# A change to a kernel

A Trainium2 kernel in raw Bass. Each change is traced through the code before it is run; then its result is given, and at the end why.

## The inputs

From the reference program:

~~~python
kernel_name = 'mk_sandwich_d1_jaxref_r8_2fe901'
~~~

The reference program's inputs, by name, type and shape:

~~~text
L0_attn_x: float32 [1, 2048, 128]
L0_attn_Wq: float32 [128, 128]
L0_attn_Wk: float32 [128, 128]
L0_attn_Wv: float32 [128, 128]
L0_attn_gq: float32 [8]
L0_attn_gk: float32 [8]
L0_attn_Wo: float32 [128, 128]
L0_attn_bo: float32 [128]
L0_attn_ln_w: float32 [128]
L0_attn_ln_b: float32 [128]
L0_ffn_ln_gamma: float32 [128]
L0_ffn_ln_beta: float32 [128]
L0_ffn_router_w: float32 [128, 8]
L0_ffn_gate_up_w: float32 [8, 128, 1024]
L0_ffn_down_w: float32 [8, 512, 128]
L0_ffn_shared_gate_up_w: float32 [128, 256]
L0_ffn_shared_down_w: float32 [128, 128]
~~~

## The kernel

This version passes the check below. Parts that the changes do not touch are left out, as marked.

~~~python
from contextlib import ExitStack
import concourse.bass as bass
from concourse import mybir
P = 128
T = 2048
D = 128
H = 16
HD = D // H
SLOTS = 4
G = 4
NG = H // G
TB = 512
SUB = TB // P
NB = T // TB
ST = T // P
E = 8
F = 512
FC = F // P
NQKV = 3 * D + H
NT = 15
NU = NT + 1
WE = 2 * F + FC * D
GS, DS = 3, 5
ROUNDS = NG * ST
LAG = 3
THRESH, SHARP, EPS, NORM_EPS = 0.29514, 15.0, 1e-5, 1e-12
QK_SCALE = 64.0
RSQRT_MAGIC = 1597463007.0
F32 = mybir.dt.float32
F32R = mybir.dt.float32r
F16 = mybir.dt.float16
BF16 = mybir.dt.bfloat16
I32 = mybir.dt.int32
U32 = mybir.dt.uint32
ALU = mybir.AluOpType
ACT = mybir.ActivationFunctionType
AX_X = mybir.AxisListType.X
LOW_SLOT, HIGH_AGAIN, LOW_AGAIN = (1, 2), (2, 1), (3, 3)
C_ID, C_MA, C_MB, C_IO = 0, P, 2 * P, 3 * P
C_FULL, C_UPTO, C_TILE = C_IO + E, C_IO + E + SUB, C_IO + E + SUB + E * E
V_LNW, V_LNB, V_GAM, V_BET, V_GQ, V_GK, V_BO = 0, 1, 2, 3, 4, 5, 5 + HD
V_GROW, V_BROW = V_BO + D, V_BO + 2 * D
NCONST, NVEC = C_TILE + NT, 5 + HD + 3 * D
K_IDENT, K_UNDER, K_ONES = 0, P, 2 * P
S_X, S_W, S_D, S_HI, S_LO, S_SIG, S_PROD, S_OUT, S_GAM, S_BET, S_RX = range(11)
X_TOP, HID_BITS = 14, 22
OUT_ROUND, TURN_ROUND, ROUTE_ROUND, RANK_ROUND, SHARED_ROUND = 1, 8, 9, 11, 14
SUM_ROUND, FINISH_ROUND = 17, 19
FIRST_UNIT, LAST_UNIT = 22, 57
PROJECT_ROUND = LAST_UNIT + LAG + 1
GATE_ROUNDS = (ST - 1, 2 * ST - 1, 3 * ST - 1, LAST_UNIT + LAG)
MAX_ROUND, BOUND_ROUND, SCALE_ROUND, SPLIT_ROUND = 17, 26, 29, 33
PROLOGUE = [("tokens", 0), ("project", 0), ("square", 0), ("tokens", 1), ("project", 1), ("high", 0),
# ... lines 54 to 56 left out
WIDE_FROM = 9
def score_pair(n):
    return (n - 2 * WIDE_FROM) % 3 if n >= 2 * WIDE_FROM else n % 2
def scores_before(n):
    return max([m + 1 for m in range(max(n - 40, 0), n) if score_pair(m) == score_pair(n)], default=0)
def unit_round(u, part):
    if u == 0:
        return (SHARED_ROUND, FIRST_UNIT - 1, SHARED_ROUND + 1)[part]
    return FIRST_UNIT + (3 * (u - 1) + part) * (LAST_UNIT + 1 - FIRST_UNIT) // (3 * NT)
def build(nc, x, wqkv, vecs, consts, ident16, wo, router, gu, down, out):
    ctx = ExitStack()
    with ctx:
        def sb(name, shape, dt=F32):
            return ctx.enter_context(nc.sbuf_tensor(name, shape, dt))
        def sem(name):
            return ctx.enter_context(nc.semaphore(name))
        const_sb = sb("const_sb", [P, NCONST])
        vec_sb = sb("vec_sb", [P, NVEC])
        id16 = sb("id16", [P, 3 * P], F16)
        wo_sb = sb("wo_sb", [P, NG, D])
        rw_sb = sb("rw_sb", [P, E])
        hid_hi = sb("hid_hi", [P, LAG, TB], F16)
        hid_lo = sb("hid_lo", [P, LAG, TB], F16)
        vg = sb("vg", [P, ST, H, HD])
        qT = sb("qT", [P, NG, TB], F16)
        coll = sb("coll", [P, NG, TB])
        gate_q = sb("gate_q", [P, TB])
# ... lines 84 to 89 left out
        tok = sb("tok", [P, SUB, D])
        xn_hi = sb("xn_hi", [P, TB], F16)
        xn_lo = sb("xn_lo", [P, TB], F16)
        xrow = sb("xrow", [P, SUB, 2 * D], F16)
        xT = sb("xT", [P, 3, 2 * P], F16)
        gu_ring = sb("gu_ring", [P, GS, 4 * F], F16)
        dn_ring = sb("dn_ring", [P, DS, 2 * FC * D], F16)
        gu_shared = sb("gu_shared", [P, 4 * P], F16)
        dn_shared = sb("dn_shared", [P, 2 * D], F16)
        y_tok = sb("y_tok", [P, 2, SUB, D])
        wmax = sb("wmax", [P, 2, E + 1])
# ... lines 101 to 120 left out
        hot = sb("hot", [P, 2, SUB, E])
        mask = sb("mask", [P, SUB, E], F16)
        full = sb("full", [P, E, SUB])
        tiles = sb("tiles", [P, E])
# ... lines 125 to 132 left out
        tilef = sb("tilef", [P, NT])
        tile_e = sb("tile_e", [P, NT], I32)
        work = sb("work", [P, E * WE + 3 * P])
        gate_c = [work[:, n * TB:(n + 1) * TB] for n in (0, 1)]
        prod = [work[:, n * TB:(n + 1) * TB] for n in (2, 3)]
        sg = [work[:, n * TB:(n + 1) * TB] for n in (4, 5)]
        hid = [work[:, n * TB:(n + 1) * TB] for n in (6, 7)]
        x1 = [work[:, n * TB:(n + 1) * TB].rearrange("p (s d) -> p s d", s=SUB) for n in (8, 9)]
        acc, result, xa = [work[:, n * TB:(n + 1) * TB].rearrange("p (s d) -> p s d", s=SUB) for n in (10, 11, 12)]
        xnT = work[:, 13 * TB:14 * TB]
        y_out = work[:, 14 * TB:14 * TB + NT * D].rearrange("p (n d) -> p n d", d=D)
        xg = work[:, 18 * TB:18 * TB + NT * D].bitcast(F16).rearrange("p (n d) -> p n d", d=2 * D)
        def gu_in(e):
            return work[:, e * WE:e * WE + (2 * F if e < E else 2 * P)]
        def down_in(e):
            return work[:, e * WE + 2 * F:(e + 1) * WE] if e < E else work[:, e * WE + 2 * P:e * WE + 3 * P]
        kT = sb("kT", [P, NG, T], F16)
        res = sb("res", [P, 2, G, TB])
        NQK = 2 * SUB * H
        with ExitStack() as pro_ctx:
            def scratch(name, shape, dt=F32):
                return pro_ctx.enter_context(nc.sbuf_tensor(name, shape, dt))
            x_sb = scratch("x_sb", [P, ST, D])
            w_qkv = scratch("w_qkv", [P, NQKV])
            w_scaled = scratch("w_scaled", [P, 2 * D + H])
            lnb_all = scratch("lnb_all", [P, P])
            ssq = scratch("ssq", [P, NQK])
            rn = scratch("rn", [P, NQK])
            rn_t = scratch("rn_t", [P, NQK])
            gk_prod = scratch("gk_prod", [P, H, HD])
            gk_s = scratch("gk_s", [P, SUB * H])
            pwork = scratch("pwork", [P, 12 * TB])
        hT = pwork[:, 0:TB]
        raw = [m.rearrange("p (s n) -> p s n", s=SUB)
               for m in (pwork[:, TB:TB + SUB * NQKV], coll[:].rearrange("p g t -> p (g t)")[:, 0:SUB * NQKV])]
        heads = [m[:, :, 0:2 * D].rearrange("p s (n d) -> p s n d", d=HD) for m in raw]
        q_out = y_tok[:].rearrange("p n s d -> p (n s d)").bitcast(F16).rearrange("p (g t) -> p g t", g=NG)
        sq = pwork[:, 6 * TB:8 * TB].rearrange("p (n d) -> p n d", d=HD)
        split = pwork[:, 8 * TB:12 * TB].bitcast(F16).rearrange(
            "p (w n s d) -> p w n s d", w=2, s=SLOTS, d=HD)
        q_dram = nc.dram_tensor("q_dram", (NB, P, NG, TB), F16).ap()
        gu_dram = nc.dram_tensor("gu_dram", (E, P, 4 * F), F16).ap()
        dn_dram = nc.dram_tensor("dn_dram", (E, P, 2 * FC * D), F16).ap()
        bound_dram = nc.dram_tensor("bound_dram", (P * 3,), F32).ap()
        xs_dram = nc.dram_tensor("xs_dram", (NT * P, 2 * D), F16).ap()
        ys_dram = nc.dram_tensor("ys_dram", (NT * P, D), F32).ap()
        S = ctx.enter_context(nc.psum_tensor("S", [P, G, TB], F32))
        AV = ctx.enter_context(nc.psum_tensor("AV", [P, TB], F32))
        GB = ctx.enter_context(nc.psum_tensor("GB", [P, TB], F32))
        UO = ctx.enter_context(nc.psum_tensor("UO", [P, 2, TB], F32))
        UB, OB = UO[:, 0, :], UO[:, 1, :]
        ident = const_sb[:, C_ID:C_ID + P]
        iota = const_sb[:, C_IO:C_IO + E]
        def col(n):
            return vec_sb[:, n:n + 1]
# ... lines 188 to 196 left out
        bound_ready = sem("bound_ready")
        bound_saved = sem("bound_saved")
        in_bounds = sem("in_bounds")
        scales = sem("scales")
        scaled = sem("scaled")
        weights_split = sem("weights_split")
        weights_saved = [sem(f"weights_saved{n}") for n in range(GS)]
        mask_ready = sem("mask_ready")
        rank_mm = sem("rank_mm")
        slot_ready = sem("slot_ready")
        tile_ready = sem("tile_ready")
        row_ready = sem("row_ready")
        scattered = sem("scattered")
        tiles_in = [sem(f"tiles_in{n}") for n in range(3)]
        tile_mm = sem("tile_mm")
        tile_turned = sem("tile_turned")
        gu_loaded = [sem(f"gu_loaded{n}") for n in range(GS)]
        dn_loaded = [sem(f"dn_loaded{n}") for n in range(DS)]
        y_ready = sem("y_ready")
        y_saved = sem("y_saved")
        y_gathered = sem("y_gathered")
        setup = sem("setup")
        pro = sem("pro")
        h_ready = sem("h_ready")
        hT_mm = sem("hT_mm")
        hT_ready = sem("hT_ready")
        qkv_mm = sem("qkv_mm")
        raw_ready = sem("raw_ready")
        sq_ready = sem("sq_ready")
        unit_ready = sem("unit_ready")
        hi_ready = sem("hi_ready")
        lo_ready = sem("lo_ready")
        repeated = sem("repeated")
        vg_ready = sem("vg_ready")
        qk_tr = sem("qk_tr")
        qk_copied = sem("qk_copied")
        q_saved = sem("q_saved")
# ... lines 234 to 236 left out
        sig_done = sem("sig_done")
        av_mm = sem("av_mm")
        gateb_mm = sem("gateb_mm")
        gateb_copied = sem("gateb_copied")
# ... lines 241 to 247 left out
        twt_ready = sem("twt_ready")
        gate_mm = sem("gate_mm")
        up_mm = sem("up_mm")
        gate_clipped = sem("gate_clipped")
        prod_ready = sem("prod_ready")
        sg_ready = sem("sg_ready")
        hid_ready = sem("hid_ready")
        hid_high = sem("hid_high")
        hid_split = sem("hid_split")
        down_mm = sem("down_mm")
        out_ready = sem("out_ready")
        out_saved = sem("out_saved")
        def late(i):
            return i == NB
        def gate_bank(i, u):
            return S[:, 0, :] if late(i) and u % 2 else GB[:]
        def up_bank(i, u):
            return (S[:, 1, :] if u % 2 else UB) if late(i) else GB[:]
        def shared_bank(i):
            return UB if late(i) else GB[:]
        def y_bank(i, u):
            return ((OB if u % 2 else AV[:]) if late(i) else GB[:])[:, 0:D]
        def tile_bank(i, t):
            return S[:, 2 + t % 2, :].bitcast(F16)[:, 0:2 * P] if late(i) else GB[:].bitcast(F16)[:, (2 + t % 2) * 2 * P:(3 + t % 2) * 2 * P]
        def turned_with(u):
            return (0, 1) if u == 0 else tuple(range(u + 1, min(u + 2, NT)))
        def turned_until(u):
            return min(u + 2, NT)
        def tile_group(t):
            return 0 if t < 2 else 1 if t < 8 else 2
        def scale(n):
            return scl[:, n:n + 1]
        def score_banks(i, k, half):
            pair = score_pair(2 * (i * ROUNDS + k) + half)
            return UO[:] if pair == 2 else S[:, 2 * pair:2 * pair + 2, :]
        def turned_bank(b, n):
            dst = (q_out if b else qT[:]) if n < 2 else kT[:, :, b * TB:(b + 1) * TB]
            return dst[:, 2 * (n % 2):2 * (n % 2) + 2, :], (UB, OB)[n % 2].bitcast(F16).rearrange("p (g t) -> p g t", g=2)
        def rsqrt(link, v, y, t):
            link(nc.vector.tensor_scalar(t.bitcast(I32), v.bitcast(I32), 1, None, ALU.logical_shift_right))
            link(nc.vector.tensor_scalar(y.bitcast(I32), t.bitcast(I32), -1.0, RSQRT_MAGIC, ALU.mult, ALU.add))
            link(nc.vector.tensor_tensor(t, y, y, ALU.mult))
            link(nc.vector.tensor_tensor(t, t, v, ALU.mult))
            link(nc.vector.scalar_tensor_tensor(out=t, in0=t, scalar=-10.0 / 3, in1=t, op0=ALU.add, op1=ALU.mult))
            link(nc.vector.scalar_tensor_tensor(out=y, in0=t, scalar=5.0, in1=y, op0=ALU.add, op1=ALU.mult))
            link(nc.vector.scalar_tensor_tensor(out=t, in0=y, scalar=-0.5 * 0.375 ** 3, in1=y, op0=ALU.mult, op1=ALU.mult))
            link(nc.vector.tensor_tensor(t, t, v, ALU.mult))
            link(nc.vector.scalar_tensor_tensor(out=y, in0=t, scalar=1.5 * 0.375, in1=y, op0=ALU.add, op1=ALU.mult))
        class Steps:
            def __init__(self, eng, s, base):
                self.eng, self.s, self.base, self.n = eng, s, base, 0
            def count(self, ins):
                self.n += 1
                ins.then_inc(self.s, 1)
            def after(self, n):
                self.eng.wait_ge(self.s, self.base + n)
            def __call__(self, ins, alone=False):
                self.count(ins)
                self.eng.wait_ge(self.s, self.base + self.n)
                if alone:
                    self.eng.memset(pause[:], 0.0)
        def wait(eng, s, value):
            if not isinstance(value, int) or value > 0:
                eng.wait_ge(s, value)
        block = ctx.enter_context(nc.Block())
        @block.sync
        def _(sp):
# ... lines 315 to 319 left out
            for e in range(E + 1):
                sp.dma_start(gu_in(e), gu[:, e * 2 * F:e * 2 * F + (2 * F if e < E else 2 * P)]).then_inc(in_weights[e // 3], 16)
                sp.dma_start(down_in(e), down[:, e * FC * D:(e + 1) * FC * D if e < E else e * FC * D + D]).then_inc(in_weights[e // 3], 16)
            sp.wait_ge(cleared, 1)
            sp.dma_start(xs_dram.rearrange("(n p) d -> p n d", p=P),
                         gu_ring[:].rearrange("p n d -> p (n d)")[:, 0:NT * 2 * D].rearrange("p (n d) -> p n d", d=2 * D)).then_inc(xs_cleared, 16)
            for b in range(NB):
                sp.wait_ge(qk_copied, 4 * b + 2)
                sp.dma_start(q_dram[b], q_out if b else qT[:]).then_inc(q_saved, 16)
            def stage(i, g):
                sp.wait_ge(gateb_mm, i * NG + g + 1)
                sp.wait_ge(score_mm, 2 * (i * ROUNDS + (g + 1) * ST))
                sp.dma_start(qT[:, g, :], q_dram[i + 1, :, g, :]).then_inc(q_staged[g], 16)
            def residual(i):
                wait(sp, out_ready, i - 2)
                sp.dma_start(x1[i % 2], x[:, (i - 1) * SUB:i * SUB, :]).then_inc(in_x1, 16)
            def save_weights(e):
                sp.wait_ge(weights_split, e + 1)
                sp.dma_start(gu_dram[e], gu_ring[:, e % GS, :]).then_inc(weights_saved[e % GS], 16)
                sp.dma_start(dn_dram[e], dn_ring[:, e % GS, :]).then_inc(weights_saved[e % GS], 16)
            def load_weights(i, t):
                m = (i - 1) * NT + t
                e = sp.value_load(tile_e[0:1, t:t + 1], min_val=0, max_val=E - 1)
                if m >= GS:
                    n = m - GS
                    sp.wait_ge(up_mm, n // NT * NU + n % NT + 2)
                sp.dma_start(gu_ring[:, m % GS, :], gu_dram[bass.ds(e, 1)].rearrange("o p n -> p (o n)")).then_inc(gu_loaded[m % GS], 16)
                if m >= DS:
                    n = m - DS
                    sp.wait_ge(down_mm, n // NT * NU + n % NT + 2)
                sp.dma_start(dn_ring[:, m % DS, :], dn_dram[bass.ds(e, 1)].rearrange("o p n -> p (o n)")).then_inc(dn_loaded[m % DS], 16)
            def load_tiles(i, n):
                t0, t1 = ((0, 2), (2, 8), (8, NT))[n]
                if n == 0:
                    sp.wait_ge(scattered, i * 2 * SUB * 16)
                    wait(sp, tile_mm, (i - 1) * NT)
                sp.dma_start(xg[:, t0:t1, :], xs_dram[t0 * P:t1 * P, :].rearrange("(n p) d -> p n d", p=P)).then_inc(tiles_in[n], 16)
            def save_y(i, t):
                if t == 0:
                    wait(sp, y_gathered, (i - 1) * 2 * SUB * 16)
                sp.wait_ge(y_ready, (i - 1) * NU + t + 2)
                sp.dma_start(ys_dram[t * P:(t + 1) * P, :], y_out[:, t, :]).then_inc(y_saved, 16)
            def save_result(i):
                sp.wait_ge(out_ready, i)
                sp.dma_start(out[:, (i - 1) * SUB:i * SUB, :], result).then_inc(out_saved, 16)
            def experts(i, attention):
                staged = 0
                sp.wait_ge(tile_ready, i)
                load_weights(i, 0)
# ... lines 369 to 374 left out
                for t in range(2, NT):
                    while attention and (staged + 1) * ST < unit_round(t - 1, 0):
                        stage(i, staged)
                        staged += 1
# ... lines 379 to 397 left out
            stage(0, 3)
            for n in range(GS):
                sp.wait_ge(weights_saved[n], len(range(n, E, GS)) * 32)
            for i in range(1, NB + 1):
                experts(i, i < NB - 1)
# ... lines 403 to 409 left out
        def _(pool):
            nc.gpsimd.memset(gu_ring[:].rearrange("p n d -> p (n d)")[:, 0:NT * 2 * D], 0.0).then_inc(cleared, 1)
            for b in range(NB):
                for done, src, dst in ((hi_ready, (0, 0), HIGH_AGAIN), (lo_ready, LOW_SLOT, LOW_AGAIN)):
# ... lines 414 to 417 left out
            def scatter(i):
                pool.wait_ge(slot_ready, i)
                pool.wait_ge(row_ready, i * 2)
                if i == 1:
                    pool.wait_ge(xs_cleared, 16)
                for n in range(3):
                    wait(pool, tiles_in[n], (i - 1) * 16)
                for n in (0, 1):
                    for j in range(SUB):
                        nc.gpsimd.indirect_dma_start(
                            xs_dram, bass.IndirectOffsetOnAxis(ap=slot[:, i % 2, n * SUB + j:n * SUB + j + 1], axis=0),
                            xrow[:, j, :], None).then_inc(scattered, 16)
            def gather(i):
                pool.wait_ge(y_saved, i * NT * 16)
                if i == 1:
                    pool.wait_ge(q_saved, NB * 16)
                wait(pool, out_ready, i - 1)
                for n in (0, 1):
                    for j in range(SUB):
                        nc.gpsimd.indirect_dma_start(
                            y_tok[:, n, j, :], None, ys_dram,
                            bass.IndirectOffsetOnAxis(ap=slot[:, i % 2, n * SUB + j:n * SUB + j + 1], axis=0)).then_inc(y_gathered, 16)
            for i in range(1, NB + 1):
                if i > 1:
# ... lines 442 to 452 left out
        def _(act):
# ... lines 454 to 457 left out
            def transposed(b):
                act.wait_ge(hT_mm, b + 1)
                wait(act, qkv_mm, b * SUB)
                nc.scalar.activation(hT, UB, ACT.Copy).then_inc(hT_ready, 1)
            def project(b):
                if b >= 2:
                    act.wait_ge(lo_ready, 2 * b - 2)
                for j in range(SUB):
                    act.wait_ge(qkv_mm, b * SUB + j + 1)
                    nc.scalar.activation(raw[b % 2][:, j, :], (GB, OB)[j % 2][:, 0:NQKV], ACT.Copy).then_inc(raw_ready, 1)
            def square(b):
                act.wait_ge(raw_ready, b * SUB + SUB)
                nc.scalar.activation(sq.rearrange("p (s n) d -> p s n d", s=SUB), heads[b % 2], ACT.Square).then_inc(sq_ready, 1)
            def high_parts(b):
                act.wait_ge(unit_ready, b + 1)
                for w in (0, 1):
                    nc.scalar.activation(split[:, w, :, 0, :].rearrange("p (s h) d -> p s h d", s=SUB),
                                         heads[b % 2][:, :, w * H:(w + 1) * H, :], ACT.Copy).then_inc(hi_ready, 1)
            def turn(b):
                for n in range(4):
                    if n == 0 and b >= 2:
                        act.wait_ge(q_saved, b * 16)
                    act.wait_ge(qk_tr, b * 4 + n + 1)
                    nc.scalar.activation(*turned_bank(b, n), ACT.Copy).then_inc(qk_copied, 1)
            def silu(i, c):
                n = (i - 1) * NU + c
                act.wait_ge(gate_clipped, n + 1)
                if c >= 2:
                    act.wait_ge(hid_ready, n - 1)
                nc.scalar.activation(sg[c % 2], gate_c[c % 2], ACT.Sigmoid, scale=scale(S_SIG)).then_inc(sg_ready, 1)
            def tile_copied(i, t):
                act.wait_ge(tile_mm, (i - 1) * NT + t + 1)
                if t >= 3:
                    act.wait_ge(up_mm, (i - 1) * NU + t - 1)
                nc.scalar.activation(xT[:, t % 3, :], tile_bank(i, t), ACT.Copy).then_inc(tile_turned, 1)
            def hidden_high(i, c):
                n = (i - 1) * NU + c
                act.wait_ge(hid_ready, n + 1)
                if c >= LAG:
                    act.wait_ge(down_mm, n - LAG + 1)
                nc.scalar.activation(hid_hi[:, c % LAG], hid[c % 2], ACT.Copy).then_inc(hid_high, 1)
            def top_weights(i):
                act.wait_ge(diff_ready, i)
                nc.scalar.activation(twt[:, i % 2, 0, :], tdiff[:], ACT.Sigmoid, scale=-1.0).then_inc(twt_ready, 1)
                nc.scalar.activation(twt[:, i % 2, 1, :], tdiff[:], ACT.Sigmoid).then_inc(twt_ready, 1)
            def sigmoids(i, k):
                for half in (0, 1):
                    act.wait_ge(score_mm, i * 2 * ROUNDS + 2 * k + half + 1)
                    nc.scalar.activation(
                        res[:, k % 2, 2 * half:2 * half + 2, :].rearrange("p h t -> p (h t)"),
                        score_banks(i, k, half).rearrange("p h t -> p (h t)"), ACT.Sigmoid,
                        bias=-SHARP * THRESH, scale=SHARP / (QK_SCALE * QK_SCALE)).then_inc(sig_done, 1)
            def rounds(i, experts, first=0):
                for k in range(first, ROUNDS):
                    sigmoids(i, k)
                    if experts:
                        if k == ROUTE_ROUND:
                            top_weights(i)
                        for u in range(NU):
                            if unit_round(u, 0) == k:
                                silu(i, u)
# ... lines 519 to 540 left out
        def _(pe):
            pe.wait_ge(in_qkv, 16)
            pe.wait_ge(in_const, 3 * 16)
            def turn_hidden(b, turned):
                pe.wait_ge(h_ready, b * SUB + SUB)
                wait(pe, qk_copied, 4 * turned)
                wait(pe, hT_ready, b)
                for j in range(SUB):
                    mm = nc.tensor.transpose(UB[:, j * P:(j + 1) * P], tok[:, j, :], ident)
                mm.then_inc(hT_mm, 1)
            def project_qkv(b, turned):
                pe.wait_ge(hT_ready, b + 1)
                if b == 0:
                    pe.wait_ge(setup, 4)
                wait(pe, qk_copied, 4 * turned)
                for j in range(SUB):
                    wait(pe, raw_ready, max(b * SUB + j - 1, 0))
                    bank, h, n = (GB, OB)[j % 2], hT[:, j * P:(j + 1) * P], 2 * D + H
                    nc.tensor.matmul(bank[:, 0:n], lnb_all[:], w_qkv[:, 0:n], start=True, stop=False)
                    nc.tensor.matmul(bank[:, 0:n], h, w_scaled[:], start=False, stop=True)
                    nc.tensor.matmul(bank[:, n:NQKV], h, w_qkv[:, n:NQKV], start=True, stop=True).then_inc(qkv_mm, 1)
            def turn_qk(b, projected, tokens):
                pe.wait_ge(raw_ready, projected * SUB)
                pe.wait_ge(hT_ready, tokens)
                pe.wait_ge(hi_ready, b * 2 + 2)
                for n in range(4):
                    pe.wait_ge(lo_ready, b * 2 + n // 2 + 1)
                    pe.wait_ge(repeated, b * 4 + n // 2 + 3)
                    if n >= 2:
                        pe.wait_ge(qk_copied, b * 4 + n - 1)
                    bank = (UB, OB)[n % 2][:].bitcast(F16)
                    for gg in (0, 1):
                        for j in range(SUB):
                            first = j * H + (2 * (n % 2) + gg) * G
                            mm = nc.tensor.transpose(
                                bank[:, gg * TB + j * P:gg * TB + (j + 1) * P],
                                split[:, n // 2, first:first + G, :, :].rearrange("p n s d -> p (n s d)"), id16[:, K_IDENT:K_IDENT + P])
                    mm.then_inc(qk_tr, 1)
            def scores(i, k):
# ... lines 580 to 584 left out
                for j in range(G):
                    if j % 2 == 0:
                        wait(pe, sig_done, scores_before(2 * (i * ROUNDS + k) + j // 2))
                        if (i, k, j) == (0, WIDE_FROM, 0):
                            pe.wait_ge(qk_copied, 4 * NB)
                        banks = score_banks(i, k, j // 2)
                    r = slice(32 * j, 32 * j + 32)
                    mm = nc.tensor.matmul(banks[:, j % 2, :], kT[r, g, s * P:(s + 1) * P], qT[r, g, :], start=True, stop=True)
                    if j % 2 == 1:
                        mm.then_inc(score_mm, 1)
            def values(i, k):
                g, s = k // ST, k % ST
                if s == 0:
                    wait(pe, coll_ready, i * NG + g)
                if i == 0:
                    pe.wait_ge(vg_ready, s // SUB + 1)
                for j in range(G):
                    if j % 2 == 0:
                        pe.wait_ge(sig_done, i * 2 * ROUNDS + 2 * k + j // 2 + 1)
                    mm = nc.tensor.matmul(AV[32 * j:32 * j + HD, :], vg[:, s, G * g + j, :], res[:, k % 2, j, :],
                                          start=s == 0, stop=s == ST - 1)
                mm.then_inc(av_mm, 1)
            def free(readers):
                for s, value in readers:
                    wait(pe, s, value)
            def gate_rows(i, g, readers):
                free(readers)
                if i == 0 and g == 0:
                    pe.wait_ge(setup, 7)
                nc.tensor.matmul(GB[:], gm_a[:], qT[:, g, :], start=True, stop=False)
                nc.tensor.matmul(GB[:], gm_b[:], qT[:, g, :], start=False, stop=True).then_inc(gateb_mm, 1)
            def project_first(i, g, readers):
                if g == 0:
                    free(readers)
                    if i == 0:
                        pe.wait_ge(in_w, 2 * 16)
                pe.wait_ge(coll_ready, i * NG + g + 1)
                for j in range(SUB):
                    nc.tensor.matmul(GB[:, j * D:(j + 1) * D], coll[:, g, j * P:(j + 1) * P], wo_sb[:, g, :],
                                     start=g == 0 and j == 0, stop=False)
            def project_last(i):
                pe.wait_ge(coll_ready, i * NG)
                for j in range(SUB):
                    mm = nc.tensor.matmul(GB[:, j * D:(j + 1) * D], coll[:, NG - 1, j * P:(j + 1) * P], wo_sb[:, NG - 1, :],
                                          start=False, stop=j == SUB - 1)
                mm.then_inc(proj_mm, 1)
            def turn_tokens(i):
                pe.wait_ge(n2_ready, i)
                for j in range(SUB):
                    mm = nc.tensor.transpose(GB[:, j * P:(j + 1) * P], tok[:, j, :], ident)
                mm.then_inc(n2_mm, 1)
            def route(i):
                pe.wait_ge(xn_ready, i * 3 - 2)
                for j in range(SUB):
                    mm = nc.tensor.matmul(GB[:, j * E:(j + 1) * E], xnT[:, j * P:(j + 1) * P], rws[:], start=True, stop=True)
                mm.then_inc(router_mm, 1)
            def rank(i):
                pe.wait_ge(mask_ready, i)
                under, ones = id16[:, K_UNDER:K_UNDER + P], id16[:, K_ONES:K_ONES + P]
                for j in range(SUB):
                    for m in range(j + 1):
                        nc.tensor.matmul(GB[:, j * E:(j + 1) * E], under if m == j else ones, mask[:, m, :], start=m == 0, stop=m == j)
                for m in range(SUB):
                    mm = nc.tensor.matmul(GB[:, SUB * E:(SUB + 1) * E], ones, mask[:, m, :], start=m == 0, stop=m == SUB - 1)
                mm.then_inc(rank_mm, 1)
            def turn_tile(i, t):
                pe.wait_ge(tiles_in[tile_group(t)], i * 16)
                if t >= 2 and late(i):
                    pe.wait_ge(tile_turned, (i - 1) * NT + t - 1)
                for w in (0, 1):
                    mm = nc.tensor.transpose(tile_bank(i, t)[:, w * P:(w + 1) * P], xg[:, t, w * P:(w + 1) * P], id16[:, K_IDENT:K_IDENT + P])
                mm.then_inc(tile_mm, 1)
            def three_passes(bank, w_hi, w_lo, v_hi, v_lo, first=True, last=True):
                for n, (w, v) in enumerate(((w_hi, v_hi), (w_hi, v_lo), (w_lo, v_hi))):
                    mm = nc.tensor.matmul(bank, w, v, start=first and n == 0, stop=last and n == 2)
                return mm
            def expand(bank, u, m, w):
                if u == 0:
                    g = gu_shared[:].rearrange("p (h w n) -> p h w n", h=2, w=2)
                    return three_passes(bank, g[:, 0, w, :], g[:, 1, w, :], xn_hi[:], xn_lo[:])
                g = gu_ring[:, m % GS, :].rearrange("p (h w n) -> p h w n", h=2, w=2)
                v = xT[:, (u - 1) % 3, :]
                for c in range(FC):
                    f = slice(c * P, (c + 1) * P)
                    mm = three_passes(bank[:, f], g[:, 0, w, f], g[:, 1, w, f], v[:, 0:P], v[:, P:2 * P])
                return mm
            def gate(i, u, readers):
                n, m = (i - 1) * NU + u, (i - 1) * NT + u - 1
                free(readers)
                if u == 0:
                    pe.wait_ge(xn_ready, i * 3)
                    pe.wait_ge(weights_split, E + 1)
                else:
                    pe.wait_ge(tile_turned, m + 1)
                    pe.wait_ge(gu_loaded[m % GS], (m // GS + 1) * 16)
                expand(gate_bank(i, u), u, m, 0).then_inc(gate_mm, 1)
                return [(gate_clipped, n + 1)]
            def up(i, u, readers):
                n, m = (i - 1) * NU + u, (i - 1) * NT + u - 1
                free(readers)
                expand(up_bank(i, u), u, m, 1).then_inc(up_mm, 1)
                return [(prod_ready, n + 1)]
            def shared_out(i, readers):
                n = (i - 1) * NU
                free(readers)
                pe.wait_ge(hid_split, n + 1)
                for j in range(SUB):
                    t = slice(j * P, (j + 1) * P)
                    mm = three_passes(shared_bank(i)[:, j * D:(j + 1) * D], hid_hi[:, 0, t], hid_lo[:, 0, t],
                                      dn_shared[:, 0:D], dn_shared[:, D:2 * D])
                mm.then_inc(down_mm, 1)
                return [(y_ready, n + 1)]
            def hidden_out(i, u, readers):
                n, m = (i - 1) * NU + u, (i - 1) * NT + u - 1
                free(readers)
                pe.wait_ge(hid_split, n + 1)
                pe.wait_ge(dn_loaded[m % DS], (m // DS + 1) * 16)
                w = dn_ring[:, m % DS, :].rearrange("p (h c d) -> p h c d", h=2, c=FC)
                for c in range(FC):
                    t = slice(c * P, (c + 1) * P)
                    mm = three_passes(y_bank(i, u), hid_hi[:, u % LAG, t], hid_lo[:, u % LAG, t], w[:, 0, c, :], w[:, 1, c, :],
                                      c == 0, c == FC - 1)
                mm.then_inc(down_mm, 1)
                return [(y_ready, n + 1)]
            def turn_tiles(i, u, readers):
                free(readers)
                for t in turned_with(u):
                    turn_tile(i, t)
                return [(tile_turned, (i - 1) * NT + turned_until(u))]
            def unit_part(i, u, part, readers):
                if part == 0:
                    return gate(i, u, readers)
                if part == 2:
                    return up(i, u, readers)
                read = []
                if u > LAG:
                    read += hidden_out(i, u - LAG, readers)
                if turned_with(u):
                    read += turn_tiles(i, u, [] if u > LAG else readers)
                return read
            def rounds(i, experts, first=0):
                readers = [(gateb_copied, i * NG)] if experts else [(qk_copied, 4 * NB)]
                for k in range(first, ROUNDS):
                    parts = [(u, part) for u in range(NU) for part in (0, 1, 2) if experts and unit_round(u, part) == k]
                    scores(i, k)
                    if experts:
# ... lines 731 to 747 left out
                    elif i > 0:
                        values(i - 1, ROUNDS - 1)
                    if (LAG, 1) in parts[:1]:
                        readers = shared_out(i, readers)
# ... lines 752 to 759 left out
            def late_out(i, u):
                n = (i - 1) * NU + u
                if u == 0:
                    shared_out(i, [(prod_ready, n + LAG)])
                else:
                    hidden_out(i, u, [(y_ready, n - 1)] if u >= 3 else [])
# ... lines 766 to 783 left out
            for i in range(1, NB):
                rounds(i, True)
            values(NB - 1, ROUNDS - 1)
            project_last(NB)
            turn_tokens(NB)
# ... lines 789 to 803 left out
        def _(dve):
# ... lines 805 to 809 left out
            def stats(link, src, first=0, count=SUB):
                for j in range(count):
                    ins = v.bn_stats(bst[:, j, :], src(j))
                    if j < count - 1:
                        link.count(ins)
                    else:
                        link(ins, alone=True)
                aggregate(link, first, count)
            def aggregate(link, first=0, count=SUB):
                for j in range(count):
                    ins = v.bn_aggr(mv[:, first + j, :], bst[:, j, :])
                    if j < count - 1:
                        link.count(ins)
                    else:
                        link(ins)
            def variance(link, out, j0, j1, second):
                e = (1.0 + EPS, EPS * EPS) if second else (1.0, EPS)
                link(v.tensor_scalar(out, mv[:, j0:j1, 1], *e, ALU.mult, ALU.add))
            link = Steps(dve, pro, 0)
            def norms(j0, j1):
                stats(link, lambda j: x_sb[:, j0 + j, :], j0, j1 - j0)
                for n in (0, 1):
                    variance(link, var12[:, n, j0:j1], j0, j1, n)
                rsqrt(link, var12[:, :, j0:j1], fac12[:, :, j0:j1], fac_t[:, :, j0:j1])
                if j0 == 0:
                    dve.wait_ge(in_const, 3 * 16)
                    v.tensor_copy(lnb_all[:], col(V_LNB).to_broadcast([P, P])).then_inc(setup, 1)
                link(v.tensor_tensor(fac2[:, j0:j1], fac12[:, 1, j0:j1], var12[:, 1, j0:j1], ALU.mult))
                link(v.tensor_tensor(fac2[:, j0:j1], fac2[:, j0:j1], fac12[:, 0, j0:j1], ALU.mult))
            def tokens(b):
                wait(dve, hT_mm, b)
                for j in range(b * SUB, (b + 1) * SUB):
                    v.tensor_scalar(tok[:, j % SUB, :], x_sb[:, j, :], mv[:, j, 0:1], fac12[:, 1, j:j + 1],
                                    ALU.subtract, ALU.mult).then_inc(h_ready, 1)
            def set_up():
                dve.wait_ge(in_qkv, 16)
                gk = vec_sb[:, V_GK:V_GK + HD].unsqueeze(1).to_broadcast([P, H, HD])
                link(v.tensor_tensor(gk_prod[:], w_qkv[:, D:2 * D].rearrange("p (h d) -> p h d", d=HD), gk, ALU.mult))
                link(v.tensor_reduce(w_qkv[:, 2 * D:2 * D + H], gk_prod[:], AX_X, ALU.add))
                v.tensor_scalar(w_scaled[:], w_qkv[:, 0:2 * D + H], col(V_LNW), None, ALU.mult).then_inc(setup, 1)
            def gate_weights():
                v.tensor_copy(gq16[:, 0:1], col(V_GQ)).then_inc(setup, 1)
                dve.wait_ge(setup, 5)
                link(v.tensor_tensor(gq_parts[:, 0:1], col(V_GQ), gq16[:, 0:1], ALU.subtract))
                link(v.tensor_copy(gq16[:, 1:2], gq_parts[:, 0:1]))
                link(v.tensor_tensor(gq_parts[:, 1:2], gq_parts[:, 0:1], gq16[:, 1:2], ALU.subtract))
                link(v.tensor_copy(gq16[:, 2:3], gq_parts[:, 1:2]))
                link(v.tensor_copy(gq_parts[:, 2:5], gq16[:, 0:3]))
                link(v.tensor_scalar(gm_t[:], const_sb[:, C_MA:C_MA + P], gq_parts[:, 2:3], None, ALU.mult))
                v.scalar_tensor_tensor(out=gm_a[:], in0=const_sb[:, C_MB:C_MB + P], scalar=gq_parts[:, 3:4], in1=gm_t[:],
                                       op0=ALU.mult, op1=ALU.add).then_inc(setup, 1)
                v.tensor_scalar(gm_b[:], const_sb[:, C_MA:C_MA + P], gq_parts[:, 4:5], None, ALU.mult).then_inc(setup, 1)
# ... lines 862 to 875 left out
            def gated_values(b):
                v.tensor_tensor(vg[:, b * SUB:(b + 1) * SUB, :, :],
                                raw[b % 2][:, :, 2 * D + H:NQKV].rearrange("p s (h d) -> p s h d", d=HD),
                                gk_s[:].rearrange("p (s h) -> p s h", s=SUB).unsqueeze(3).to_broadcast([P, SUB, H, HD]),
                                ALU.mult).then_inc(vg_ready, 1)
            def low_parts(b):
                for w in (0, 1):
                    dve.wait_ge(hi_ready, b * 2 + w + 1)
                    hi, lo = (split[:, w, :, n, :].rearrange("p (s h) d -> p s h d", s=SUB) for n in (0, LOW_SLOT[w]))
                    v.tensor_tensor(lo, heads[b % 2][:, :, w * H:(w + 1) * H, :], hi, ALU.subtract).then_inc(lo_ready, 1)
# ... lines 886 to 901 left out
            def collapse(i, g):
                dve.wait_ge(av_mm, i * ROUNDS + (g + 1) * ST)
                dve.wait_ge(gateb_copied, i * NG + g + 1)
                if g == 0:
                    wait(dve, proj_mm, i)
                v.tensor_tensor(coll[:, g, :], AV[:], gate_q[:], ALU.mult).then_inc(coll_ready, 1)
# ... lines 908 to 939 left out
            def expert_in(i):
                dve.wait_ge(n2_mm, i)
                v.tensor_scalar(xnT, GB[:], scale(S_GAM), scale(S_BET), ALU.mult, ALU.add).then_inc(xn_ready, 1)
            def shared_in(i):
                dve.wait_ge(xn_ready, i * 3 - 2)
                v.tensor_copy(xn_hi[:], xnT).then_inc(xn_ready, 1)
                dve.wait_ge(xn_ready, i * 3 - 1)
                v.tensor_tensor(xn_lo[:], xnT, xn_hi[:], ALU.subtract).then_inc(xn_ready, 1)
            def rows_scaled(i, link):
                rows = [grow[:, n, :].unsqueeze(1).to_broadcast([P, SUB, D]) for n in (0, 1)]
                link(v.tensor_tensor(xa, tok[:], rows[0], ALU.mult))
                link(v.tensor_tensor(xa, xa, rows[1], ALU.add))
            def rows_split(i):
                wait(dve, scattered, (i - 1) * 2 * SUB * 16)
                v.tensor_copy(xrow[:, :, 0:D], xa).then_inc(row_ready, 1)
                dve.wait_ge(row_ready, i * 2 - 1)
                v.tensor_tensor(xrow[:, :, D:2 * D], xa, xrow[:, :, 0:D], ALU.subtract).then_inc(row_ready, 1)
# ... lines 957 to 996 left out
            def hidden(i, u, part):
                n = (i - 1) * NU + u
                if part == 0:
                    dve.wait_ge(gate_mm, n + 1)
                    if u >= 2:
                        dve.wait_ge(sg_ready, n - 1)
                    v.tensor_scalar(gate_c[u % 2], gate_bank(i, u), scale(S_HI), scale(S_LO), ALU.min, ALU.max).then_inc(gate_clipped, 1)
                else:
                    dve.wait_ge(up_mm, n + 1)
                    dve.wait_ge(gate_clipped, n + 1)
                    if u >= 2:
# ... lines 1008 to 1010 left out
            def hidden_low(i, u):
                n = (i - 1) * NU + u
                if not late(i):
                    dve.wait_ge(hid_ready, n + 1)
                    if u >= LAG:
                        dve.wait_ge(down_mm, n - LAG + 1)
                    v.tensor_copy(hid_hi[:, u % LAG], hid[u % 2]).then_inc(hid_high, 1)
                dve.wait_ge(hid_high, n + 1)
                v.tensor_tensor(hid_lo[:, u % LAG], hid[u % 2], hid_hi[:, u % LAG], ALU.subtract).then_inc(hid_split, 1)
            def tile_copied(i, t):
                dve.wait_ge(tile_mm, (i - 1) * NT + max(t + 1, 2))
                if t >= 3:
                    dve.wait_ge(up_mm, (i - 1) * NU + t - 1)
                v.tensor_copy(xT[:, t % 3, :], tile_bank(i, t)).then_inc(tile_turned, 1)
            def outputs(i, u):
                dve.wait_ge(down_mm, (i - 1) * NU + u + 1)
                if u == 0:
                    v.tensor_scalar(acc, shared_bank(i).rearrange("p (s d) -> p s d", s=SUB), scale(S_OUT), None, ALU.mult).then_inc(y_ready, 1)
                    return
                if u == 1:
                    wait(dve, y_saved, (i - 1) * NT * 16)
                v.tensor_scalar(y_out[:, u - 1, :], y_bank(i, u), scale(S_OUT), None, ALU.mult).then_inc(y_ready, 1)
            def drain(i, n):
                if late(i) and n < 2:
                    hidden_low(i, NU - 2 + n)
                outputs(i, NU - LAG + n)
                if not late(i) and n < 2:
                    hidden_low(i, NU - 2 + n)
# ... lines 1039 to 1053 left out
            def weight_max(e):
                if e % 3 == 0:
                    dve.wait_ge(in_weights[e // 3], 3 * 32)
                for n, src in enumerate((gu_in(e), down_in(e))):
                    link.count(v.tensor_reduce(wmax[:, n, e:e + 1], src, AX_X, ALU.max, apply_absolute_value=True))
            def bound_all():
                link.after(link.n)
                link.count(v.tensor_reduce(bound[:, 1:3], wmax[:], AX_X, ALU.max))
                link(v.tensor_reduce(bound[:, 0:1], vec_sb[:, V_GAM:V_BET + 1], AX_X, ALU.add, apply_absolute_value=True))
                v.tensor_scalar(bound[:, 0:1], bound[:, 0:1], 11.32, None, ALU.mult).then_inc(bound_ready, 1)
# ... lines 1064 to 1070 left out
                def col_of(n):
                    return scl[:, n:n + 1]
# ... lines 1073 to 1086 left out
            def split_weights(e):
                if e < E:
# ... lines 1089 to 1091 left out
                    if e >= GS:
                        dve.wait_ge(weights_saved[e % GS], e // GS * 32)
                else:
                    gu_to, dn_to = gu_shared[:], dn_shared[:]
# ... lines 1096 to 1109 left out
            def sum_up(i, link):
                dve.wait_ge(y_gathered, i * 2 * SUB * 16)
                for n in (0, 1):
                    for j in range(SUB):
                        link.count(v.scalar_tensor_tensor(out=acc[:, j, :], in0=y_tok[:, n, j, :], scalar=twt[:, i % 2, n, j:j + 1],
                                                          in1=acc[:, j, :], op0=ALU.mult, op1=ALU.add))
                    link.after(link.n)
                stats(link, lambda j: acc[:, j, :])
            def finish(i, link):
                variance(link, s_var, 0, SUB, False)
                rsqrt(link, s_var, s_fac, s_t)
                for j in range(SUB):
                    link.count(v.tensor_scalar(acc[:, j, :], acc[:, j, :], mv[:, j, 0:1], s_fac[:, j:j + 1],
                                               ALU.subtract, ALU.mult))
                link.after(link.n)
                dve.wait_ge(out_saved, i * 16)
                v.tensor_tensor(result, acc, x1[i % 2], ALU.add).then_inc(out_ready, 1)
            def gates(i, g):
                dve.wait_ge(gateb_mm, i * NG + g + 1)
                wait(dve, coll_ready, i * NG + g)
                v.tensor_scalar(gate_q[:], GB[:], 1.0 / QK_SCALE, None, ALU.mult).then_inc(gateb_copied, 1)
# ... lines 1131 to 1189 left out
def _layout(inputs):
# ... lines 1191 to 1201 left out
    gq = np.tile(a["attn_gq"], P // HD)[:, None]
# ... lines 1203 to 1218 left out
def kernel(**inputs):
# ... lines 1220 to 1225 left out
    for name, a in _layout(inputs).items():
        a = _np.ascontiguousarray(a)
        arrays[f"in_{name}"] = a
        args.append(nc.dram_tensor(f"in_{name}", a.shape, _mybir.dt.from_np(a.dtype), kind="ExternalInput").ap())
    args.append(nc.dram_tensor("out_0", (P, ST, D), _mybir.dt.float32, kind="ExternalOutput").ap())
# ... lines 1231 to 1235 left out
~~~

## The check

Each version is built for the chip and then run in the instruction-level simulator with its race detector on. The run must end, and the outputs must be finite and agree with the reference within bounds. A version can fail by a data race, a semaphore race, a deadlock, NaN or inf, wrong values, a read of memory that it has not written, or a refusal by the build. The simulator fills memory that was never written with NaN and refuses most reads of bytes that still belong to an earlier tile. The race detector takes semaphore waits and drains, with what follows from them, as order. Queue order serves between TensorE's matmuls and transposes, except in the row-tile case below; on another engine it does not order a compute instruction's write after an earlier compute instruction's read, whatever the distance. It also counts as data races, when nothing orders them, two engines on one PSUM bank and 32-partition quadrant, reads included; two matmuls from different row tiles of one tiling mode into one bank and quadrant; and two Pool instructions in which different Q7 cores both read or both write the same 16 partitions, the cores being counted from each operand's start partition. A wait on an engine's compute instruction covers its earlier compute instructions. Most reads of SBUF or PSUM bytes last written under another tensor's name are refused, padding included.

## Change 1, to the kernel above

~~~diff
--- before.py
+++ after.py
@@ -148,6 +148,9 @@
             return work[:, e * WE + 2 * F:(e + 1) * WE] if e < E else work[:, e * WE + 2 * P:e * WE + 3 * P]
         kT = sb("kT", [P, NG, T], F16)
         res = sb("res", [P, 2, G, TB])
+        kT_rows, res_rows, vg_rows = kT[:].rearrange("p g t -> p (g t)"), res[:].rearrange("p n g t -> p (n g t)").bitcast(F16), vg[:].rearrange("p s h d -> p (s h d)").bitcast(F16)
+        gu_more = [kT_rows[:, n * 4 * F:(n + 1) * 4 * F] for n in range(4)] + [res_rows[:, n * 4 * F:(n + 1) * 4 * F] for n in (2, 3)]
+        dn_more = [vg_rows[:, n * 2 * FC * D:(n + 1) * 2 * FC * D] for n in range(4)]
         NQK = 2 * SUB * H
         with ExitStack() as pro_ctx:
             def scratch(name, shape, dt=F32):
@@ -212,6 +215,8 @@
         tile_turned = sem("tile_turned")
         gu_loaded = [sem(f"gu_loaded{n}") for n in range(GS)]
         dn_loaded = [sem(f"dn_loaded{n}") for n in range(DS)]
+        gu_extra = [sem(f"gu_extra{n}") for n in range(len(gu_more))]
+        dn_extra = [sem(f"dn_extra{n}") for n in range(len(dn_more))]
         y_ready = sem("y_ready")
         y_saved = sem("y_saved")
         y_gathered = sem("y_gathered")
@@ -269,6 +274,20 @@
             return ((OB if u % 2 else AV[:]) if late(i) else GB[:])[:, 0:D]
         def tile_bank(i, t):
             return S[:, 2 + t % 2, :].bitcast(F16)[:, 0:2 * P] if late(i) else GB[:].bitcast(F16)[:, (2 + t % 2) * 2 * P:(3 + t % 2) * 2 * P]
+        def gu_place(i, t):
+            m, n = (i - 1) * NT + t, t - GS
+            if late(i) and n >= 0:
+                if n < len(gu_more):
+                    return gu_more[n], gu_extra[n], 16
+                m = (i - 1) * NT + t - len(gu_more)
+            return gu_ring[:, m % GS, :], gu_loaded[m % GS], (m // GS + 1) * 16
+        def dn_place(i, t):
+            m, n = (i - 1) * NT + t, t - DS
+            if late(i) and n >= 0:
+                if n < len(dn_more):
+                    return dn_more[n], dn_extra[n], 16
+                m = (i - 1) * NT + t - len(dn_more)
+            return dn_ring[:, m % DS, :], dn_loaded[m % DS], (m // DS + 1) * 16
         def turned_with(u):
             return (0, 1) if u == 0 else tuple(range(u + 1, min(u + 2, NT)))
         def turned_until(u):
@@ -340,14 +359,19 @@
             def load_weights(i, t):
                 m = (i - 1) * NT + t
                 e = sp.value_load(tile_e[0:1, t:t + 1], min_val=0, max_val=E - 1)
-                if m >= GS:
-                    n = m - GS
+                if late(i) and t == GS:
+                    sp.wait_ge(av_mm, NB * ROUNDS)
+                more_gu, more_dn = (len(gu_more), len(dn_more)) if late(i) else (0, 0)
+                to, loaded, _ = gu_place(i, t)
+                if m >= GS and not (more_gu and GS <= t < GS + more_gu):
+                    n = m - GS - (more_gu if t >= GS else 0)
                     sp.wait_ge(up_mm, n // NT * NU + n % NT + 2)
-                sp.dma_start(gu_ring[:, m % GS, :], gu_dram[bass.ds(e, 1)].rearrange("o p n -> p (o n)")).then_inc(gu_loaded[m % GS], 16)
-                if m >= DS:
-                    n = m - DS
+                sp.dma_start(to, gu_dram[bass.ds(e, 1)].rearrange("o p n -> p (o n)")).then_inc(loaded, 16)
+                to, loaded, _ = dn_place(i, t)
+                if m >= DS and not (more_dn and DS <= t < DS + more_dn):
+                    n = m - DS - (more_dn if t >= DS else 0)
                     sp.wait_ge(down_mm, n // NT * NU + n % NT + 2)
-                sp.dma_start(dn_ring[:, m % DS, :], dn_dram[bass.ds(e, 1)].rearrange("o p n -> p (o n)")).then_inc(dn_loaded[m % DS], 16)
+                sp.dma_start(to, dn_dram[bass.ds(e, 1)].rearrange("o p n -> p (o n)")).then_inc(loaded, 16)
             def load_tiles(i, n):
                 t0, t1 = ((0, 2), (2, 8), (8, NT))[n]
                 if n == 0:
@@ -658,11 +682,11 @@
                 for n, (w, v) in enumerate(((w_hi, v_hi), (w_hi, v_lo), (w_lo, v_hi))):
                     mm = nc.tensor.matmul(bank, w, v, start=first and n == 0, stop=last and n == 2)
                 return mm
-            def expand(bank, u, m, w):
+            def expand(bank, u, i, w):
                 if u == 0:
                     g = gu_shared[:].rearrange("p (h w n) -> p h w n", h=2, w=2)
                     return three_passes(bank, g[:, 0, w, :], g[:, 1, w, :], xn_hi[:], xn_lo[:])
-                g = gu_ring[:, m % GS, :].rearrange("p (h w n) -> p h w n", h=2, w=2)
+                g = gu_place(i, u - 1)[0].rearrange("p (h w n) -> p h w n", h=2, w=2)
                 v = xT[:, (u - 1) % 3, :]
                 for c in range(FC):
                     f = slice(c * P, (c + 1) * P)
@@ -676,13 +700,13 @@
                     pe.wait_ge(weights_split, E + 1)
                 else:
                     pe.wait_ge(tile_turned, m + 1)
-                    pe.wait_ge(gu_loaded[m % GS], (m // GS + 1) * 16)
-                expand(gate_bank(i, u), u, m, 0).then_inc(gate_mm, 1)
+                    pe.wait_ge(*gu_place(i, u - 1)[1:])
+                expand(gate_bank(i, u), u, i, 0).then_inc(gate_mm, 1)
                 return [(gate_clipped, n + 1)]
             def up(i, u, readers):
                 n, m = (i - 1) * NU + u, (i - 1) * NT + u - 1
                 free(readers)
-                expand(up_bank(i, u), u, m, 1).then_inc(up_mm, 1)
+                expand(up_bank(i, u), u, i, 1).then_inc(up_mm, 1)
                 return [(prod_ready, n + 1)]
             def shared_out(i, readers):
                 n = (i - 1) * NU
@@ -698,8 +722,8 @@
                 n, m = (i - 1) * NU + u, (i - 1) * NT + u - 1
                 free(readers)
                 pe.wait_ge(hid_split, n + 1)
-                pe.wait_ge(dn_loaded[m % DS], (m // DS + 1) * 16)
-                w = dn_ring[:, m % DS, :].rearrange("p (h c d) -> p h c d", h=2, c=FC)
+                pe.wait_ge(*dn_place(i, u - 1)[1:])
+                w = dn_place(i, u - 1)[0].rearrange("p (h c d) -> p h c d", h=2, c=FC)
                 for c in range(FC):
                     t = slice(c * P, (c + 1) * P)
                     mm = three_passes(y_bank(i, u), hid_hi[:, u % LAG, t], hid_lo[:, u % LAG, t], w[:, 0, c, :], w[:, 1, c, :],
~~~

### Trace

1. Hunks in order.
 - New views: `gu_more` has six pieces, four over `kT` and two over `res`. `dn_more` has four pieces over `vg`.
 - New semaphores: six `gu_extra` and four `dn_extra`.
 - `gu_place` and `dn_place` map (i, t) to buffer, semaphore and threshold.
 - `load_weights` gains a wait on `av_mm`, takes its targets from the place functions, and gets new conditions and values for the `up_mm` and `down_mm` waits.
 - `expand` takes `i` and reads through `gu_place`. `gate` waits through it, and `up` passes `i`.
 - `hidden_out` waits and reads through `dn_place`.

2. Sizes of the views.
 - `kT` holds 4*2048 = 8192 F16 per partition, and four pieces of 4*F = 2048 fill it exactly.
 - `res` holds 2*4*512 = 4096 F32, or 8192 F16. Pieces 2 and 3 are F16 4096 to 8191, which is `res[:, 1]`.
 - `vg` holds 16*16*8 = 2048 F32, or 4096 F16. Four pieces of 2*FC*D = 1024 fill it.
 - No bytes are added. F16 matmul operands in SBUF are legal, and each read comes after a DMA under the same tensor's name. Bounds and names are in order.

3. Are the old readers of `kT`, `res` and `vg` finished?
 - Extra pieces start at t = GS = 3 for gu and t = DS = 5 for dn, in pass i = NB = 4.
 - At t == 3 SP does `sp.wait_ge(av_mm, NB * ROUNDS)`, which is 4*64 = 256.
 - `values` increments once per (i, k), so 256 is `values(3, 63)`, the last.
 - The last `scores` is earlier on the PE queue, and the wait covers earlier PE instructions.
 - The ACT writes of `res` precede through `sig_done`. Those of `kT` precede through `qk_copied`, and the DVE writes of `vg` through `vg_ready`.
 - The dn pieces come later on SP, behind the same wait. This closes.

4. Can that wait deadlock?
 - `experts(4)` begins with `sp.wait_ge(tile_ready, i)`.
 - Tile choice for pass 4 follows `values(NB - 1, ROUNDS - 1)`, `project_last(NB)` and `turn_tokens(NB)`, so by then `av_mm` is already 256 or about to be.
 - SP staging is not owed in this pass, since `attention` is false. No cycle appears.

5. Ring indices, gu, pass 4, where (i-1)*NT = 45.
 - t = 0, 1, 2: m = 45, 46, 47, slots 0, 1, 2, threshold 256. The wait for t = 0 has n = 42, giving 2*16+12+2 = 46, unit 13 of pass 3, the old occupant.
 - t = 3 to 8: extra pieces, each used once, threshold 16 each.
 - t = 9: place index 45+9-6 = 48, slot 0, threshold (16+1)*16 = 272. Sixteen earlier loads made 256, so the value matches.
 - `expand` and `gate` call the same function with u-1, so reader and writer agree on buffer and threshold.

6. Does the release wait match the occupant?
 - t = 9: `n = m - GS - (more_gu ...)` = 54-3-6 = 45. `up_mm` >= 3*16+0+2 = 50 is unit 1, the reader of t = 0 in slot 0. Correct.
 - t = 10 waits for 51 and t = 11 for 52, the readers of t = 1 and t = 2. Correct.
 - t = 12: place index 57-6 = 51, slot 0. The previous occupant has index 48, which is t = 9, read by unit 10. Its `up` is `up_mm` = 48+11 = 59.
 - The code computes n = 57-9 = 48, and 48//15*16 + 48%15 + 2 = 48+3+2 = 53. That is unit 4, which read `gu_more[0]`.
 - The subtraction leaves n in shifted ring numbering, while the wait formula reads it as a true tile number. They agree only while the occupant is t < 3.
 - t = 13 waits for 54 where 60 is needed, and t = 14 waits for 55 where 61 is needed.

7. The same test for dn.
 - t = 5 to 8 are extra. t = 9 has index 50, slot 0, n = 45, `down_mm` >= 50, the reader of t = 0. Correct.
 - t = 13 has index 54, slot 4, occupant t = 4, n = 49, wait 54. Correct.
 - t = 14 has index 55, slot 0, occupant t = 9, read by unit 10 at `down_mm` 59. The code has n = 59-9 = 50 and waits for 48+5+2 = 55. This is short by four units.

8. Does another wait on SP close t = 12 for gu?
 - Loads 9, 10 and 11 wait only for `up_mm` 50, 51, 52 and dn counts 50, 51, 52. None reaches unit 10.
 - `save_y(i, t)` waits for `y_ready` of unit t+1, whose down product comes some units after its up product. Such a wait could reach `up` of unit 10 if `save_y(4, 7)` stood before load 12.
 - That part of `experts` is left out, as is most of the late unit order. It cannot be counted as a closing line. A save placed after the load, or with a larger lag, leaves the gap.
 - For dn at t = 14, only `save_y(4, 9)` ahead of the load would close it.

9. Consequence at t = 12.
 - The DMA of t = 12 writes `gu_ring[:, 0, :]` once `up_mm` is 53. Unit 10 reads that slot in its gate and up products, up to `up_mm` 59. Nothing printed orders the write after those reads.
 - Nothing printed orders it after the DMA of t = 9 into the same slot either. SP waits on no `gu_loaded`, and the reader's completion was what implied it.
 - The Trainium skill's page on DMA bandwidth and descriptors states that two DMAs through the same engine are not ordered and that only the completion semaphore orders them.
 - Both DMAs also increment `gu_loaded[0]`, so the PE wait for 272 could be met partly by the later DMA's increments. This is a semaphore race as a side effect of the same missing order.

10. Remaining places.
 - Pass 1 to 3: `more_gu` and `more_dn` are 0 and the place functions return the old values, so behaviour is unchanged.
 - The per-piece semaphores are used once each and have no reuse hazard.

11. Forecast. Passes 1 to 3 and the first nine late loads are sound. The first fault met is the load of t = 12 into gu slot 0, gated on unit 4 instead of unit 10; dn slot 0 at t = 14 repeats it. The overlapping write is a data race, with the shared semaphore a second symptom. Only a `save_y` wait in the left-out lines could hide it. Expected failure: a data race.

Verdict before the run: it fails with a data race (chance of passing: 14 in 100).

### Result

The version failed with a data race.

~~~text
RaceCondition: Single-core race (core 0)
WRITE(gu_ring) without proper synchronization with prior op READ(gu_ring) which is PE instruction #4518, but this WRITE is only synchronized with PE instructions through #4502. The current op is SDMA packets on HWDGE queue of SP (qSPDynamicHW) engines 0,1,2,3,4,5,6,7,8,9,10,11,12,13,14,15 (#242 on engine 0).
Prior Instruction I-9803 :  PE Matmult out=[dt.float32@GB_set:[[512, 128], [1, 128]]] in=[dt.float16@xT_set+128:[[768, 128], [1, 128]], dt.float16@gu_ring_set:[[6144, 128], [1, 128]]] start_tensor_calc=False stop_tensor_calc=False tile_size=(128, 128) tile_position=(0, 0) 
Current Instruction I-1488 :  SP DMACopy out=[dt.float16@gu_ring_set:[[6144, 128], [1, 2048]], R64[SP_bcreg0_lo:SP_bcreg0_hi]] in=[dt.float16@gu_dram_set:R[SP_tmp_1486][[2048, 128], [1, 2048]], R64[SP_bcreg0_lo:SP_bcreg0_hi]] queue=qSPDynamicHW mode=Copy oob_is_err=True cce_op=AluOpType.bypass single_packet=False ant_dge_precooked=True  update:S[gu_loaded0]+=16
~~~

## Trying a fix

Steps 6 and 7 found it. `READ(gu_ring)`, PE #4518, is the second gate product of unit 10: `xT_set+128`, GB and slot 0. The `WRITE(gu_ring)` loads t = 12, covered only through #4502. Shifts must end at t = 12 for gu, 14 for dn.

~~~diff
--- before.py
+++ after.py
@@ -365,10 +365,10 @@
                 to, loaded, _ = gu_place(i, t)
                 if m >= GS and not (more_gu and GS <= t < GS + more_gu):
-                    n = m - GS - (more_gu if t >= GS else 0)
+                    n = m - GS - (more_gu if GS <= t < 2 * GS + more_gu else 0)
                     sp.wait_ge(up_mm, n // NT * NU + n % NT + 2)
                 sp.dma_start(to, gu_dram[bass.ds(e, 1)].rearrange("o p n -> p (o n)")).then_inc(loaded, 16)
                 to, loaded, _ = dn_place(i, t)
                 if m >= DS and not (more_dn and DS <= t < DS + more_dn):
-                    n = m - DS - (more_dn if t >= DS else 0)
+                    n = m - DS - (more_dn if DS <= t < 2 * DS + more_dn else 0)
                     sp.wait_ge(down_mm, n // NT * NU + n % NT + 2)
                 sp.dma_start(to, dn_dram[bass.ds(e, 1)].rearrange("o p n -> p (o n)")).then_inc(loaded, 16)
~~~

Loads 12 to 14 of gu now wait for `up_mm` 59, 60 and 61, and dn load 14 waits for `down_mm` 59, each the last reader of its slot. Those are the values of the kernel before the change, so a new deadlock is unlikely. Targets, thresholds and earlier loads stay. The remaining risk is a left-out late use of `kT`, `res` or `vg`, or a second fault behind the first. That risk looks small. Chance of passing: 90 in 100.

The patched version passed the check.

The pass confirms the release waits of both rings together; the dn line was not tested alone, and the patched version was not run on a chip. The patch cures the fault and adds no wait beyond what slot reuse needs. All ten extra pieces stay. Given up is the too early issue of gu loads 12 to 14 and dn load 14.

## Why change 1 failed

The deciding rule comes from the code and the message: a write into a ring slot has to wait for the last reader of the tile that held it. Before the change, `n = m - GS` and `n = m - DS` always named that tile. A chip is exposed too, since the DMA can overwrite weights still to be read. The Trainium skill's DMA page says that DMA engines do not wait on semaphores, so only SP's wait protects the slot.

The trace in hindsight. Step 6 decided it, and its numbers hold: wait 53 where 59 is needed at t = 12, then 54 against 60 and 55 against 61. Step 7 holds for dn at t = 14, 55 against 59. Step 8 rested on left-out lines; the result settles that no wait there reaches the reported read, though some order likely carries SP past the printed 53. The short dn wait follows from the code, but whether a left-out wait on SP covered it was not tested; the patched version waits for 59 there. The semaphore race of step 9 was not reported; the patched version orders load 12 behind the unit that waited for the count of load 9.

To carry over. When extra buffers are spliced into a ring, work out for each later load which tile last held the slot, and run the release wait past the first lap. A fixed shift is right only while the occupant predates the splice.
